# A change to a kernel

A Trainium2 kernel in Tile for eight cores. Each change is traced through the code before it is run; then its result is given, and at the end why.

## The inputs

From the reference program:

~~~python
kernel_name = 'mk_adj_preln_d1_adj_r2_568cc6'
_drawn_inputs = setup_float32
def setup_float32(seed: int=0):
    np.random.seed(seed)
    _w = jnp.asarray
    def _rec_inputs():
        import jax
        import jax.numpy as jnp
        _gk = jax.random.key(0)
        x = 7.22e-05 + 1 * jax.random.normal(jax.random.fold_in(_gk, 1), (4096, 256), jnp.float32)
        _a = jax.random.bernoulli(jax.random.fold_in(_gk, 2), 0.000488281, (4096, 4096))
        _a = jnp.logical_or(_a, jnp.eye(4096, dtype=bool))
        _af = _a.astype(jnp.float32)
        _af = _af * jax.random.uniform(jax.random.fold_in(_gk, 3), (4096, 4096), jnp.float32, 0.05, 1)
        adj = _af
        return (x, adj)
    x, adj = _rec_inputs()
    def _L0_gnn_setup():
        import jax, jax.numpy as jnp
        import numpy as np
        N = 8192
        F_IN = 256
        F_OUT = 256
        key = jax.random.key(0)
        k = jax.random.split(key, 6)
        h = jax.random.normal(k[0], (N, F_IN), dtype=jnp.float32)
        adj = jax.random.uniform(k[1], (N, N), dtype=jnp.float32)
        W_neigh = jax.random.normal(k[2], (F_OUT, F_IN), dtype=jnp.float32) * (1.0 / np.sqrt(F_IN))
        b_neigh = jax.random.normal(k[3], (F_OUT,), dtype=jnp.float32) * 0.01
        W_self = jax.random.normal(k[4], (F_OUT, F_IN), dtype=jnp.float32) * (1.0 / np.sqrt(F_IN))
        b_self = jax.random.normal(k[5], (F_OUT,), dtype=jnp.float32) * 0.01
        return {'h': h, 'adj': adj, 'W_neigh': W_neigh, 'b_neigh': b_neigh, 'W_self': W_self, 'b_self': b_self}
    _L0_gnn_all = _L0_gnn_setup()
    _L0_gnn_in = {k: v for k, v in _L0_gnn_all.items() if k in ('W_neigh', 'b_neigh', 'W_self', 'b_self')}
    del _L0_gnn_all
    return {'x': x, 'adj': adj, 'L0_gnn_W_neigh': _L0_gnn_in['W_neigh'], 'L0_gnn_b_neigh': _L0_gnn_in['b_neigh'], 'L0_gnn_W_self': _L0_gnn_in['W_self'], 'L0_gnn_b_self': _L0_gnn_in['b_self']}
def setup_float32(seed=0):
    import zlib
    import numpy as np
    out = dict(_drawn_inputs(seed))
    spreads = {}
    factors = {'L0_gnn_b_neigh': 8.0, 'L0_gnn_b_self': 8.0}
    for name, (base, spread) in spreads.items():
        noise = np.random.default_rng([zlib.crc32(name.encode()), seed]).standard_normal(out[name].shape)
        drawn = base * np.exp(spread * noise) if base else spread * noise
        out[name] = jnp.asarray(drawn.astype(out[name].dtype))
    for name, factor in factors.items():
        out[name] = (out[name] * factor).astype(out[name].dtype)
    return out
def setup_inputs():
    return {k: jnp.asarray(v).astype(jnp.bfloat16) for k, v in setup_float32(0).items()}
~~~

## The kernel

This version passes the check below.

~~~python
import concourse.bass as bass
import concourse.tile as tile
from concourse import mybir
from concourse.libnrt import PhysicalAddress, get_dma_mask_from_physical, logical_to_physical_core_id
from concourse.masks import make_identity
BF = mybir.dt.bfloat16
F32 = mybir.dt.float32
I32 = mybir.dt.int32
ALU = mybir.AluOpType
ACTF = mybir.ActivationFunctionType
ENG = mybir.EngineType
NR = 8
ND = 4
F = 256
RPC = 512
NB = RPC // 128
GW = 258
PW = 258
SYNC = mybir.DependencyInfo(mybir.DependencyClass.Sync, mybir.DependencyReason.DATA)
def input_shard_spec():
    return {"x": (("core_a", "core_b", "hbm"), None), "adj": (None, "core_a")}
def phys_of(arm, rank):
    base = arm.logical - arm.logical % NR
    return logical_to_physical_core_id(base + rank, arm.node_id_4 & 1, trn_type="TRN2")
def kernel(tc, ins, outs):
    nc = tc.nc
    x, adj = ins["x"], ins["adj"]
    wn, bn = ins["L0_gnn_W_neigh"], ins["L0_gnn_b_neigh"]
    ws, bs = ins["L0_gnn_W_self"], ins["L0_gnn_b_self"]
    out = outs[0]
    with (
        tc.sbuf_pool(name="const", bufs=1) as cp,
        tc.sbuf_pool(name="work", bufs=2) as wp,
        tc.psum_pool(name="pacc", bufs=4) as pacc,
        tc.psum_pool(name="pt", bufs=2) as ptp,
        tc.psum_pool(name="pm", bufs=2) as pmp,
        tc.manual_schedule(engines={ENG.PE, ENG.Activation, ENG.DVE, ENG.Pool, ENG.SP}),
    ):
        xk = cp.tile([128, NB, F], BF, name="xk")
        xv = x.rearrange("(I m e) f -> I m (e f)", I=2, e=2)
        wnat = [cp.tile([128, 2, F], BF, name=f"wnat{w}") for w in range(2)]
        nc.sync.dma_start(out=xk[:, 0], in_=xv[0, :, 0:F])
        nc.scalar.dma_start(out=wnat[0][:, 0], in_=wn[0:128])
        nc.sync.dma_start(out=wnat[0][:, 1], in_=wn[128:256])
        A = [[[cp.tile([128, 8, cols], BF, name=f"A{h}{I}{c}") for c in range(RPC // cols)] for I in range(2)]
             for h, cols in enumerate((RPC // 2, RPC))]
        for arm in tc.SwitchCoreId([ENG.SP]):
            rank = arm.logical % NR
            for h in range(2):
                for I in range(2):
                    row = (rank if h else (rank + ND) % NR) * RPC + 256 * I
                    for c, a in enumerate(A[h][I]):
                        cols = a.shape[2]
                        for p in range(ND):
                            col = p * RPC + c * cols
                            nc.sync.dma_start(out=a[32 * p:32 * p + 32], in_=adj[row:row + 256, col:col + cols].rearrange("(r g) k -> r g k", g=8))
        warm = cp.tile([128, 512], BF, name="warm")
        nc.vector.memset(warm[:], 0.0)
        idb = cp.tile([128, 128], BF, name="idb")
        make_identity(nc, idb[:])
        nc.gpsimd.dma_start(out=xk[:, 1], in_=xv[0, :, F:2 * F])
        nc.gpsimd.dma_start(out=xk[:, 2:4].rearrange("p e f -> p (e f)"), in_=xv[1])
        b2 = cp.tile([2, F], BF, name="b2")
        ones = cp.tile([2, 128], BF, name="ones")
        nc.vector.memset(ones[:], 1.0)
        GO = cp.tile([128, NB, GW], BF, name="GO")
        nc.gpsimd.memset(GO[:, :, F:GW], 1.0)
        nc.gpsimd.dma_start(out=wnat[1][:], in_=ws.rearrange("(b p) f -> p b f", p=128))
        for b, bias in enumerate((bn, bs)):
            nc.gpsimd.dma_start(out=b2[b:b + 1, :], in_=bias.rearrange("(o f) -> o f", o=1))
        PS = [cp.tile([128, PW], BF, name=f"PS{j}") for j in range(NB)]
        deg = cp.tile([128, NB], F32, name="deg")
        epst = cp.tile([128, 1], F32, name="epst")
        tiny = cp.tile([128, 1], F32, name="tiny")
        nc.vector.memset(epst[:], 1e-5)
        nc.scalar.activation(tiny[:], epst[:], ACTF.Sqrt)
        pwarm = pacc.tile([128, 512], F32, name="pwarm", tag="acc")
        def keep_warm(n, cols=512):
            for _ in range(n):
                nc.tensor.matmul(pwarm[:, 0:cols], lhsT=warm[:, 0:128], rhs=warm[:, 0:cols], start=True, stop=True)
        keep_warm(5)
        stats = cp.tile([128, NB, 6], F32, name="stats")
        mv = cp.tile([128, NB, 2], F32, name="mv")
        rstd = cp.tile([128, NB], F32, name="rstd")
        h = cp.tile([128, NB, F], BF, name="h")
        def stat(i):
            nc.vector.bn_stats(out=stats[:, i], in_=xk[:, i])
        def aggregate(i):
            nc.vector.bn_aggr(out=mv[:, i], in_=stats[:, i])
        def center(i, mean=None):
            mean = mv[:, i, 0:1] if mean is None else mean
            nc.vector.tensor_scalar(out=h[:, i], in0=xk[:, i], scalar1=mean, scalar2=0.0, op0=ALU.subtract, op1=ALU.max)
        def deviation(b, e=None):
            e = b + 1 if e is None else e
            nc.scalar.activation(rstd[:, b:e], mv[:, b:e, 1], ACTF.Sqrt, bias=epst[:], scale=1.0)
        def reciprocal_std(b, e=None):
            e = b + 1 if e is None else e
            nc.vector.reciprocal(rstd[:, b:e], rstd[:, b:e])
        wT = [cp.tile([128, 2, F], BF, name=f"wT{w}") for w in range(2)]
        def w_transpose(w, ob, evac=nc.scalar.copy):
            pw = pacc.tile([128, 2, 128], BF, name="pw", tag="acc")
            for fh in range(2):
                nc.tensor.transpose(pw[:, fh], wnat[w][:, ob, fh * 128:(fh + 1) * 128], idb[:])
            evac(wT[w][:, :, ob * 128:(ob + 1) * 128], pw[:])
        hT = cp.tile([128, 2, NB, 128], BF, name="hT")
        def h_transpose(i, evac=nc.scalar.copy):
            ph = ptp.tile([128, 2, 128], BF, name="ph", tag="t")
            for fh in range(2):
                nc.tensor.transpose(ph[:, fh], h[:, i, fh * 128:(fh + 1) * 128], idb[:])
            evac(hT[:, :, i], ph[:])
        def project(i, w, dst, pool=pmp, tag="m", parts=1):
            pg = pool.tile([128, F], F32, name="pg", tag=tag)
            for c in range(parts):
                cs = slice(c * F // parts, (c + 1) * F // parts)
                for fh in range(2):
                    nc.tensor.matmul(pg[:, cs], lhsT=hT[:, fh, i], rhs=wT[w][:, fh, cs], start=(fh == 0), stop=(fh == 1))
            nc.scalar.activation(dst, pg[:], ACTF.Copy, scale=rstd[:, i:i + 1])
        GM = [cp.tile([128, 4, GW], BF, name=f"GM{i}") for i in range(NB)]
        PT = [cp.tile([128, PW], BF, name=f"PT{j}") for j in range(NB)]
        OB = [[cp.tile([128, NR // n, F], BF, name=f"OB{j}{D}") for D in range(n)] for j, n in enumerate((1, 1, 1, 2))]
        with tc.collective(replica_groups=[list(range(NR))], shared_outs=[o[:] for o in GM + PT + sum(OB, [])], sems=NB + 2 + NB + 1 + 1) as cc:
            arrived_g, arrived_pt = cc.sems[0:NB], cc.sems[NB:NB + 2]
            arrived_ob = [cc.sems[6:7], cc.sems[7:8], cc.sems[8:9], cc.sems[9:11]]
            sent = cc.sems[11]
            def send_g(i):
                for arm in tc.SwitchCoreId([ENG.Pool]):
                    rank = arm.logical % NR
                    P = rank % ND
                    there = [PhysicalAddress.from_phys(phys_of(arm, rank - P + q)) for q in range(ND)]
                    def piece(u):
                        return ([GO[32 * u:32 * u + 32, i]],
                                [bass.Dst(GM[i][32 * P:32 * P + 32, u], rid=pa.rid, pnc=pa.pnc, write_sem=arrived_g[i].sem) for pa in there])
                    cc.remote_dma_fused([bass.RemoteDMATransfer(dma_engine_mask=0xFFFF, pieces=[piece(u) for u in range(4)])], local_sem=sent)
            AT = [[cp.tile([128, 8, 128], I32, name=f"AT{h}{i}") for i in range(NB)] for h in range(2)]
            def transpose_adj(h, i, I):
                parts = A[h][i // 2]
                src = parts[I if len(parts) == 2 else 0][:].bitcast(I32).rearrange("p (g e) (w c) -> p e w g c", e=2, c=32)[:, i % 2]
                if len(parts) == 1:
                    src = src[:, 4 * I:4 * I + 4]
                nc.vector.transpose(AT[h][i][:, 4 * I:4 * I + 4].rearrange("p w (r g) -> p w g r", g=4), src)
            selft = cp.tile([128, NB, F], F32, name="selft")
            def project_self(i):
                project(i, 1, selft[:, i], *((pmp, "m") if i >= 2 else (pacc, "acc")))
            mean0 = cp.tile([128, 1], F32, name="mean0")
            scaled = cp.tile([128, F], BF, name="scaled")
            nc.vector.tensor_scalar(out=scaled[:], in0=xk[:, 0], scalar1=1.0 / F, scalar2=0.0, op0=ALU.mult, op1=ALU.add, accum_out=mean0[:])
            center(0, mean0[:])
            w_transpose(0, 0)
            stat(0)
            h_transpose(0)
            aggregate(0)
            w_transpose(0, 1, nc.vector.tensor_copy)
            deviation(0)
            keep_warm(2, 128)
            stat(1)
            aggregate(1)
            reciprocal_std(0)
            center(1)
            deviation(1)
            project(0, 0, GO[:, 0, 0:F], parts=2)
            send_g(0)
            stat(2)
            reciprocal_std(1)
            aggregate(2)
            h_transpose(1)
            stat(3)
            center(2)
            project(1, 0, GO[:, 1, 0:F])
            send_g(1)
            aggregate(3)
            deviation(2, 4)
            center(3)
            h_transpose(2)
            h_transpose(3)
            reciprocal_std(2, 4)
            transpose_adj(0, 0, 0)
            project(2, 0, GO[:, 2, 0:F])
            send_g(2)
            transpose_adj(0, 1, 0)
            project(3, 0, GO[:, 3, 0:F])
            send_g(3)
            pb = pmp.tile([128, F], F32, name="pb", tag="m")
            nc.tensor.matmul(pb[:], lhsT=ones[:], rhs=b2[:], start=True, stop=True)
            bsum = cp.tile([128, F], F32, name="bsum")
            xb = cp.tile([128, NB, F], F32, name="xb")
            nc.scalar.copy(bsum[:], pb[:])
            for b in range(NB):
                nc.gpsimd.tensor_tensor(out=xb[:, b], in0=xk[:, b], in1=bsum[:], op=ALU.add)
            for ob in range(2):
                w_transpose(1, ob)
            for i in range(3):
                project_self(i)
            for j, I in ((0, 1), (1, 1), (2, 0), (3, 0), (2, 1), (3, 1)):
                transpose_adj(0, j, I)
            for i in range(NB):
                cc.wait_inc(arrived_g[i], 64, acquire=[GM[i][:]])
            def mm(acc, h, j, i, first, last, cols=(0, GW - 1)):
                for u in range(4):
                    lw = AT[h][j][:, 4 * (i // 2) + u].bitcast(BF).rearrange("p (r e) -> p r e", e=2)[:, :, i % 2]
                    nc.tensor.matmul(acc[:], lhsT=lw, rhs=GM[i][:, u, cols[0]:cols[1]], start=(first and u == 0), stop=(last and u == 3))
            def send_partial(j):
                for arm in tc.SwitchCoreId([ENG.Pool]):
                    rank = arm.logical % NR
                    p1 = phys_of(arm, rank ^ ND)
                    pa = PhysicalAddress.from_phys(p1)
                    cc.remote_dma(PT[j][:], PS[j][:], remote_sem=arrived_pt[j // 2], pid=pa.pnc, routing_id=pa.rid, dma_engine_mask=get_dma_mask_from_physical(arm.pa.phys, p1), local_sem=sent)
            def partial(j, acc):
                nc.scalar.copy(PS[j][:, 0:F], acc[:, 0:F])
                d, hi, lo = deg[:, j:j + 1], PS[j][:, F:F + 1], PS[j][:, F + 1:F + 2]
                nc.scalar.activation(d, acc[:, F:F + 1], ACTF.Identity, bias=epst[:], scale=1.0)
                nc.scalar.copy(hi, d)
                nc.scalar.activation(lo, hi, ACTF.Identity, bias=d, scale=-1.0)
                send_partial(j)
            acc = [pacc.tile([128, GW - 1], F32, name="acc", tag="acc") for _ in range(2)]
            for i in range(NB):
                for j in range(2):
                    mm(acc[j], 0, j, i, i == 0, i == NB - 1)
                if i == 1:
                    project_self(3)
            partial(0, acc[0])
            partial(1, acc[1])
            acc = [pacc.tile([128, GW - 1], F32, name="acc", tag="acc") for _ in range(2)]
            for I in range(2):
                for j in range(2):
                    for i in (2 * I, 2 * I + 1):
                        mm(acc[j], 0, j + 2, i, i == 0, i == NB - 1)
                    if I == 1:
                        partial(j + 2, acc[j])
            for i in range(NB):
                nc.vector.tensor_tensor(out=selft[:, i], in0=selft[:, i], in1=xb[:, i], op=ALU.add)
            outv = out.rearrange("(r I m e) f -> I e m r f", r=NR, I=2, e=2)
            def divide(j, sums, recip, cols):
                t = wp.tile([128, F], BF, name="t")
                n = cols[1] - cols[0]
                c = slice(*cols)
                nc.vector.scalar_tensor_tensor(out=t[:, 0:n], in0=sums, scalar=recip, in1=selft[:, j, c], op0=ALU.mult, op1=ALU.add)
                nc.vector.tensor_tensor(out=OB[j][0][:, 0, c], in0=t[:, 0:n], in1=xk[:, j, c], op=ALU.max)
            def gather_sums(j, a):
                rd = wp.tile([128, 1], F32, name="rd")
                num = wp.tile([128, F], F32, name="num")
                nc.vector.tensor_tensor(out=rd[:], in0=a[:, F:F + 1], in1=pdeg[:, j:j + 1], op=ALU.add)
                nc.vector.tensor_tensor(out=num[:], in0=a[:, 0:F], in1=PT[j][:, 0:F], op=ALU.add)
                nc.vector.reciprocal(rd[:], rd[:])
                return num, rd
            def finish(j, a):
                if j < 2:
                    num, rd = gather_sums(j, a)
                else:
                    num, rd = a, wp.tile([128, 1], F32, name="rd")
                    nc.vector.reciprocal(rd[:], a[:, F:F + 1])
                divide(j, num[:, 0:F], rd[:], (0, F))
                deliver(j)
            def finish_aside(j, a):
                num, rd = gather_sums(j, a)
                nc.scalar.activation(num[:], num[:], ACTF.Copy, scale=rd[:])
                t = wp.tile([128, F], BF, name="t")
                nc.gpsimd.tensor_tensor(out=t[:], in0=num[:], in1=selft[:, j], op=ALU.add)
                for b, I in ((2, 0), (2, 1)):
                    transpose_adj(1, b, I)
                nc.vector.tensor_tensor(out=OB[j][0][:, 0], in0=t[:], in1=xk[:, j], op=ALU.max)
                deliver(j)
            def deliver(j, last=False):
                n = len(OB[j])
                for arm in tc.SwitchCoreId([ENG.Pool, ENG.SP]):
                    rank = arm.logical % NR
                    p0 = phys_of(arm, 0)
                    if rank == 0:
                        for D in range(n):
                            group = range(NR // n * D, NR // n * (D + 1))
                            got = sum(get_dma_mask_from_physical(phys_of(arm, r), p0).bit_count() for r in group if r)
                            cc.wait_inc(arrived_ob[j][D], got, acquire=[OB[j][D][:]])
                            nc.sync.dma_start(out=outv[j // 2, j % 2, :, group.start:group.stop], in_=OB[j][D][:])
                    else:
                        pa = PhysicalAddress.from_phys(p0)
                        D, slot = divmod(rank, NR // n)
                        cc.remote_dma(OB[j][D][:, slot], OB[j][0][:, 0], remote_sem=arrived_ob[j][D], pid=pa.pnc, routing_id=pa.rid,
                                      dma_engine_mask=get_dma_mask_from_physical(arm.pa.phys, p0), local_sem=sent)
                    if last:
                        total = NB * 16 + NB * 8 + (NB * get_dma_mask_from_physical(arm.pa.phys, p0).bit_count() if rank else 0)
                        cc.wait_inc(sent, total, acquire_for_writing=[GO[:]] + [p[:] for p in PS] + [o[:] for o in sum(OB, [])], block_collective=True)
            for h in range(2):
                cc.wait_inc(arrived_pt[h], 16, acquire=[PT[2 * h][:], PT[2 * h + 1][:]])
            pdeg = cp.tile([128, NB], F32, name="pdeg")
            own = [pacc.tile([128, GW - 1], F32, name="acc", tag="acc") for j in range(NB)]
            for j, I in ((0, 0), (0, 1), (1, 0), (1, 1)):
                transpose_adj(1, j, I)
            for j in range(2):
                nc.gpsimd.tensor_tensor(out=pdeg[:, j:j + 1], in0=PT[j][:, F:F + 1], in1=PT[j][:, F + 1:F + 2], op=ALU.add)
            for j in range(NB - 1):
                if j == 2:
                    nc.tensor.matmul(own[j][:], lhsT=idb[:], rhs=PT[j][:, 0:F + 1], start=True, stop=False)
                    nc.tensor.matmul(own[j][:, F:F + 1], lhsT=idb[:], rhs=PT[j][:, F + 1:F + 2], start=False, stop=False)
                for i in range(NB):
                    mm(own[j], 1, j, i, j < 2 and i == 0, i == NB - 1)
                if j == 0:
                    finish_aside(j, own[j])
                else:
                    finish(j, own[j])
                if j == 1:
                    for I in range(2):
                        transpose_adj(1, 3, I)
            j = NB - 1
            low, high = own[j], pmp.tile([128, F // 2 + 1], F32, name="high", tag="m")
            cut = F // 2
            nc.tensor.matmul(high[:], lhsT=idb[:], rhs=PT[j][:, cut:F + 1], start=True, stop=False)
            nc.tensor.matmul(high[:, F - cut:], lhsT=idb[:], rhs=PT[j][:, F + 1:F + 2], start=False, stop=False)
            for i in range(NB):
                mm(high, 1, j, i, False, i == NB - 1, (cut, F + 1))
            nc.tensor.matmul(low[:, 0:cut], lhsT=idb[:], rhs=PT[j][:, 0:cut], start=True, stop=False)
            for i in range(NB):
                mm(low[:, 0:cut], 1, j, i, False, i == NB - 1, (0, cut))
            rd = wp.tile([128, 1], F32, name="rd")
            nc.vector.reciprocal(rd[:], high[:, F - cut:])
            divide(j, high[:, 0:F - cut], rd[:], (cut, F))
            divide(j, low[:, 0:cut], rd[:], (0, cut))
            deliver(j, last=True)
~~~

## The check

Each version is built for the chip and then run in the instruction-level simulator with its race detector on. The run must end, and the outputs must be finite and agree with the reference within bounds. A version can fail by a data race, a semaphore race, a deadlock, NaN or inf, wrong values, a read of memory that it has not written, or a refusal by the build. The simulator fills memory that was never written with NaN and refuses most reads of bytes that still belong to an earlier tile. Tile gives a tile its slot at its first write; tiles of one tag take their slots in the order in which the code first writes them, while other ready work may be reordered; a deadlock over slots is found when the kernel is built. The race detector takes semaphore waits and drains, with what follows from them, as order. Queue order serves between TensorE's matmuls and transposes, except in the row-tile case below; on another engine it does not order a compute instruction's write after an earlier compute instruction's read, whatever the distance. It also counts as data races, when nothing orders them, two engines on one PSUM bank and 32-partition quadrant, reads included; two matmuls from different row tiles of one tiling mode into one bank and quadrant; and two Pool instructions in which different Q7 cores both read or both write the same 16 partitions, the cores being counted from each operand's start partition. A wait on an engine's compute instruction covers its earlier compute instructions. Most reads of SBUF or PSUM bytes last written under another tensor's name are refused, padding included.

## Change 1, to the kernel above

~~~diff
--- before.py
+++ after.py
@@ -147,49 +147,38 @@
             center(0, mean0[:])
             w_transpose(0, 0)
             stat(0)
+            aggregate(0)
+            stat(1)
             h_transpose(0)
-            aggregate(0)
             w_transpose(0, 1, nc.vector.tensor_copy)
-            deviation(0)
             keep_warm(2, 128)
-            stat(1)
             aggregate(1)
-            reciprocal_std(0)
+            deviation(0, 2)
             center(1)
-            deviation(1)
+            reciprocal_std(0, 2)
             project(0, 0, GO[:, 0, 0:F], parts=2)
             send_g(0)
+            keep_warm(1, 128)
             stat(2)
-            reciprocal_std(1)
             aggregate(2)
-            h_transpose(1)
-            stat(3)
-            center(2)
+            h_transpose(1, nc.vector.tensor_copy)
             project(1, 0, GO[:, 1, 0:F])
             send_g(1)
+            center(2)
+            stat(3)
+            h_transpose(2)
             aggregate(3)
             deviation(2, 4)
             center(3)
-            h_transpose(2)
-            h_transpose(3)
             reciprocal_std(2, 4)
             transpose_adj(0, 0, 0)
             project(2, 0, GO[:, 2, 0:F])
             send_g(2)
-            transpose_adj(0, 1, 0)
-            project(3, 0, GO[:, 3, 0:F])
-            send_g(3)
-            pb = pmp.tile([128, F], F32, name="pb", tag="m")
-            nc.tensor.matmul(pb[:], lhsT=ones[:], rhs=b2[:], start=True, stop=True)
-            bsum = cp.tile([128, F], F32, name="bsum")
-            xb = cp.tile([128, NB, F], F32, name="xb")
-            nc.scalar.copy(bsum[:], pb[:])
-            for b in range(NB):
-                nc.gpsimd.tensor_tensor(out=xb[:, b], in0=xk[:, b], in1=bsum[:], op=ALU.add)
+            h_transpose(3)
             for ob in range(2):
                 w_transpose(1, ob)
-            for i in range(3):
-                project_self(i)
+            transpose_adj(0, 1, 0)
+            project_self(0)
             for j, I in ((0, 1), (1, 1), (2, 0), (3, 0), (2, 1), (3, 1)):
                 transpose_adj(0, j, I)
             for i in range(NB):
@@ -215,8 +204,19 @@
             for i in range(NB):
                 for j in range(2):
                     mm(acc[j], 0, j, i, i == 0, i == NB - 1)
-                if i == 1:
-                    project_self(3)
+                    if i == 0 and j == 0:
+                        project(3, 0, GO[:, 3, 0:F])
+                        send_g(3)
+                    if i < 2 and (i or j):
+                        project_self(1 + i + j)
+                    if i == 1 and j == 0:
+                        pb = ptp.tile([128, F], F32, name="pb", tag="t")
+                        nc.tensor.matmul(pb[:], lhsT=ones[:], rhs=b2[:], start=True, stop=True)
+                        bsum = cp.tile([128, F], F32, name="bsum")
+                        xb = cp.tile([128, NB, F], F32, name="xb")
+                        nc.scalar.copy(bsum[:], pb[:])
+                        for b in range(NB):
+                            nc.gpsimd.tensor_tensor(out=xb[:, b], in0=xk[:, b], in1=bsum[:], op=ALU.add)
             partial(0, acc[0])
             partial(1, acc[1])
             acc = [pacc.tile([128, GW - 1], F32, name="acc", tag="acc") for _ in range(2)]
~~~

### Trace

1. Hunks, in order.
 - Hunk 1, prologue: `aggregate(0)`, `stat(1)` move before `h_transpose(0)`. The scalar roots become `deviation(0, 2)` and `reciprocal_std(0, 2)`, touching `rstd[:, 0:2]` and `mv`.
 - `keep_warm(1, 128)` is added, on `pwarm` (tag `acc`).
 - `h_transpose(1)` evacuates with `nc.vector.tensor_copy`. `project(1)` and `send_g(1)` move before `center(2)`. `h_transpose(2)` and `h_transpose(3)` move (tag `t`).
 - `project(3)`, `send_g(3)`, the `pb`/`bsum`/`xb` block and `project_self(1)`, `project_self(2)` leave this place. `project_self(0)` stays.
 - Hunk 2, first accumulation loop: `if i == 1: project_self(3)` becomes `project(3)` plus `send_g(3)` at i=0, j=0; `project_self(1 + i + j)` under `i < 2 and (i or j)`; and the `pb` block at i=1, j=0, with `pb` now in `ptp`, tag `t`.

2. Statistics. `stats[:, 0]` and `stats[:, 1]` are written by `stat(0)` and `stat(1)`, and `mv` 0 and 1 by `aggregate(0)` and `aggregate(1)`. `deviation(0, 2)` reads `mv[:, 0:2, 1]`, both written before it. `center(1)` reads `mv[:, 1, 0:1]`, and the early `center(0, mean0[:])` is unchanged. `reciprocal_std(0, 2)` then inverts columns 0 and 1 once each; no later call repeats either column. `project(0)` and `project(1)` scale by `rstd` after that. Closed by `reciprocal_std(0, 2)` standing before `project(0, 0, ...)`.

3. The second half: `aggregate(2)` follows `stat(2)`, `center(2)` follows it, and `h_transpose(2)` follows `center(2)`. `aggregate(3)` follows `stat(3)`, then `deviation(2, 4)`, `center(3)`, `reciprocal_std(2, 4)`, and only later `h_transpose(3)`. `hT[:, :, 3]` is thus written before `project(3)` in the loop. VectorE may read PSUM and write SBUF, so the new evacuation of `ph` is legal; source and destination are both bf16. No gap here.

4. PSUM slots. The pools hold 4 + 2 + 2 = 8 banks. Tag `acc` is first written in this order: `pwarm`, two `pw` of w=0, two `pw` of w=1, one `pg` from `project_self(0)`, then `acc[0]`, `acc[1]`. The fifth tile needs a slot from an earlier one. Does the added `keep_warm(1, 128)` touch `pwarm` after reuse? It stands before both `w_transpose(1, ob)`, so the last use precedes the reuse. `project_self(0)` takes a slot from a `pw` already evacuated, and the two `acc` tiles take the next. None of these needs a result from a later matmul.

5. Tag `t`: four `ph` tiles, then `pb`. `pb` is 256 fp32 = 1024 bytes, within one 2 KiB bank. It takes the slot of `ph` number 2, whose evacuation precedes. The `pb` matmul reads `ones` and `b2`, both written in the prologue. `bsum` is written by ScalarE from `pb`, and GpSimd reads only SBUF in the `xb` additions, so the PSUM prohibition on GpSimd is respected. `xb` is read after the loop by `in1=xb[:, i]`. Names resolve, because the block runs at i=1, j=0 before that use.

6. Does moving `send_g(3)` below the waits stop the cores? The lines are `cc.wait_inc(arrived_g[i], 64, acquire=[GM[i][:]])` for i = 0 to 3, now ahead of `send_g(3)` in the code. If one blocking engine both performed the wait for `arrived_g[3]` and issued `send_g(3)`, every core would wait for a piece that no core has sent. The printed lines do not state which engine holds these waits. A wait held on SP, or at the readers of `GM[3]`, leaves PE able to run `mm(acc[0], 0, 0, 0, ...)`, then `project(3, ...)`, then Pool to send. `GM[3]` is first read at i=3, after the send at i=0. So a deadlock is possible but is not established by the lines; the point stays open with some weight.

7. Counts at the end. The `sent` total is `NB * 16 + NB * 8 + ...`, which presupposes four `send_g` calls. They are now `send_g(0)`, `send_g(1)`, `send_g(2)` in the prologue and `send_g(3)` once in the loop, since `i == 0 and j == 0` holds on a single trip. `arrived_g[3]` receives the same increments as before. No count moves.

8. Run the new loop by hand for `project_self`.
 - i=0, j=0: `(i or j)` is 0, so no call; `project(3)` and `send_g(3)` run.
 - i=0, j=1: condition true, argument 1 + 0 + 1 = 2.
 - i=1, j=0: condition true, argument 1 + 1 + 0 = 2.
 - i=1, j=1: condition true, argument 1 + 1 + 1 = 3.
 - i=2 and i=3: `i < 2` false, no call.
 The calls are therefore 2, 2, 3, plus `project_self(0)` earlier. Is `project_self(1)` called anywhere else? The old `for i in range(3): project_self(i)` was removed and replaced by `project_self(0)` alone. No call with argument 1 remains.

9. Consequence. `project_self(i)` is the only producer of a fresh `selft[:, i]`, through `nc.scalar.activation(dst, pg[:], ACTF.Copy, scale=rstd[:, i:i + 1])`. `selft` is `[128, NB, F]` fp32 in the `const` pool, with a name of its own and one buffer. After the loop, `nc.vector.tensor_tensor(out=selft[:, i], in0=selft[:, i], in1=xb[:, i], op=ALU.add)` runs for i = 0 to 3. At i=1 it reads 256 fp32 values per partition that nothing has written. This holds on every core and every schedule. The simulator fills such bytes with NaN, so the sum becomes NaN too, and `divide(1, ...)` would take it into `t` before the maximum with `xk[:, 1]`.

10. The duplicate `project_self(2)` writes the same values twice from the same `hT` and `wT[1]`. Both writes are on ScalarE, through two `pg` tiles of tag `m`, and the reader on VectorE comes after both. It is redundant but harmless. In `pmp` the tiles run `pg` 0, 1, 2, 3, then self 2, 2, 3, then `high`; each is evacuated by ScalarE right after its matmuls, so the two slots turn over.

11. `mm` groups interleaved with the new matmuls: `acc[0]` and `acc[1]` keep their own banks while `pg` and `pb` open in others. The Trainium skill's PSUM page says that a first matmul clears written-bits only over its own bank and quadrants, so the open sums of `acc` survive.

12. Forecast. The certain fault is the index `1 + i + j`, which yields 2, 2, 3 and leaves `selft[:, 1]` unwritten before its first read. The position of `send_g(3)` behind the waits is only a possible hang, resting on an engine not printed. The read of never-written bytes is expected as the first failure; the NaN that follows from it is the nearest other name for the same event.

Verdict before the run: it reads memory that it has not written, or goes out of bounds (chance of passing: 3 in 100).

### Result

The version read memory that it had not written, or went out of bounds.

~~~text
concourse.bass_interp.WorkerFailure: Worker process crashed during simulation: 1 (exit code 1), 2 (exit code 1), 3 (exit code 1), 4 (exit code 1), 5 (exit code 1), 6 (exit code 1), 7 (exit code 1), 8 (exit code 1)
Worker 1 raised RuntimeError: Attempt to read data for sbuf tensor selft_12475 (id: 55) accessed memory that's uninitialized
(The other workers' errors are in this exception's `raised`, and on stderr.)
~~~

## Trying a fix

Steps 8 and 9 found this fault. The tensor `selft_12475` that worker 1 names is `selft`, and the uninitialized bytes are `selft[:, 1]`, since `1 + i + j` yields 2, 2, 3. The three calls must name 1, 2, 3 in turn, which `2 * i + j` gives.

~~~diff
--- before.py
+++ after.py
@@ -209,5 +209,5 @@
                         send_g(3)
                     if i < 2 and (i or j):
-                        project_self(1 + i + j)
+                        project_self(2 * i + j)
                     if i == 1 and j == 0:
                         pb = ptp.tile([128, F], F32, name="pb", tag="t")
~~~

The pairs (0,1), (1,0), (1,1) now give 1, 2, 3, so every column of `selft` is written before the additions read it. `project_self(1)` takes an `acc` slot instead of an `m` slot while two sums are open; four slots leave one that is already evacuated. The late `send_g(3)` should not hang, because these `wait_inc` calls hold no engine and the uses of `GM[3]` that wait come after it. A second hidden fault is the remaining, small risk. Chance of passing: 91 in 100.

The patched version passed the check.

The run confirms that distinct arguments for the three calls clear the message, and that the late `send_g(3)` passes beside them; it was not run on a chip. The patch cures the fault, because the missing producer call now exists and the redundant second projection of block 2 is gone. It gives up no part of the change and adds no wait.

## Why change 1 failed

The deciding rule, that memory must be written before it is read, comes from the check and the message. Before the change, `for i in range(3): project_self(i)` and `project_self(3)` covered every block. That the add after the loop is the read is likely, since the message prints no instruction.

A chip would be harmed too (not run): by the code, block 1 would take whatever SBUF held in place of its self projection, and `divide(1, ...)` would carry it into the output.

The trace in hindsight. Steps 8 and 9 decided it, and they hold on the point that decides. One consequence in step 9 is false: "so the sum becomes NaN too" does not occur in the run, because the message shows the read itself raising `RuntimeError`. Step 10 is also wrong that every tile of tag `m` is evacuated by ScalarE: `high` is read by VectorE, in `nc.vector.reciprocal(rd[:], high[:, F - cut:])` and in `divide`. As `high` is the last tile of its tag, nothing waits for its slot, and the slip does not matter.

Step 6 left a hang open over an unprinted engine for the waits. By default `cc.wait_inc` executes nothing and holds no engine; later reads and writes of `GM[i]` wait. `GM[3]` is first read at i = 3, after `send_g(3)` at i = 0, so there is no cycle there. The patched version keeps that placement and passed, so that doubt was no second fault.

To carry over. When a plain loop of producer calls is spread over trips of another loop through index arithmetic, list the arguments on every admitted trip and check that each block read later appears among them.
